# A change to a kernel

A Trainium2 kernel in raw Bass. Each change is traced through the code before it is run; then its result is given, and at the end why.

## The inputs

From the reference program:

~~~python
kernel_name = 'mk_prb_d2_jaxref_r4_4f7185'
~~~

The reference program's inputs, by name, type and shape:

~~~text
L0_attn_x: float32 [16, 512, 256]
L0_attn_Wq: float32 [1024, 256]
L0_attn_Wk: float32 [1024, 256]
L0_attn_Wv: float32 [1024, 256]
L0_attn_Wa: float32 [1024, 256]
L0_attn_ba: float32 [1024]
L0_attn_Wb: float32 [16, 256]
L0_attn_bb: float32 [16]
L0_attn_Wg: float32 [1024, 256]
L0_attn_Wo: float32 [256, 1024]
L0_attn_qcw: float32 [1024, 1, 4]
L0_attn_qcb: float32 [1024]
L0_attn_kcw: float32 [1024, 1, 4]
L0_attn_kcb: float32 [1024]
L0_attn_vcw: float32 [1024, 1, 4]
L0_attn_vcb: float32 [1024]
L0_attn_ln_w: float32 [64]
L0_attn_ln_b: float32 [64]
L0_ffn_W_base: float32 [256, 256]
L0_ffn_b_base: float32 [256]
L0_ffn_gate_W: float32 [10, 256]
L0_ffn_gate_b: float32 [10]
L0_ffn_lora_down: float32 [10, 4, 256]
L0_ffn_lora_up: float32 [10, 256, 4]
L1_attn_w_qkv: float32 [256, 768]
L1_attn_b_qkv: float32 [768]
L1_attn_w_out: float32 [256, 256]
L1_attn_b_out: float32 [256]
L1_ffn_kernel: float32 [256, 256]
L1_ffn_bias: float32 [256]
L1_ffn_a: float32 [256, 16]
L1_ffn_b: float32 [16, 256]
~~~

## The kernel

This version passes the check below. Parts that the changes do not touch are left out, as marked.

~~~python
import numpy as np
import concourse.bass as bass
from concourse import mybir
from contextlib import ExitStack
B, T, HID = 16, 512, 256
H, DK, DV, TAPS = 16, 64, 64, 4
HD = H * DV
C = 16
GB = 8
GROUPS = B // GB
P = GB * C
STEPS = (T // C) * GROUPS
HP = H // 2
MT = 3 * HD // 128
ROW = DV + C
SLOT = DV + 2 * C
E, R = 10, 4
ER = E * R
EPS = 1e-5
F1_USES, F2_USES = 4, 4
F_USES = F1_USES + F2_USES
def front1_use(s):
    return 0 if isinstance(s, int) and s == 0 else F_USES * s - F2_USES
def front2_use(s):
    return F_USES * s + (F2_USES if isinstance(s, int) and s == STEPS - 1 else F_USES)
F_BANKS = 2
CONV_BANKS = MT // 4
CONV_OPS = MT * (TAPS - 1)
VALUES_SCALED = 1
SHARED_FROM = 11
FIRST_SHARES = (0, 1, 2)
LAST_SHARES = tuple(range(SHARED_FROM, C))
SHARED = FIRST_SHARES + LAST_SHARES
SHARES = [(r, t) for r in LAST_SHARES for t in range(r, C)]
DOT_BLOCKS = ((0, 4), (4, 9), (9, 15))
SOLVE_OPS = len(DOT_BLOCKS) + C + 3 * (C - 1) + 1
def solved(r):
    return 1 + 4 * r + 1 + min(max(r - 1, 0), len(DOT_BLOCKS) - 1)
ADDS_BEFORE, ADDS_PER_ROW = 2, 2
TAP_GROUPS = CONV_BANKS * (TAPS - 1)
DECAY_OPS = C + 1
def accumulated(r):
    return DECAY_OPS + 1 + sum(2 if t in SHARED else 3 for t in range(r + 1))
POOL_OPS = accumulated(C - 1)
RSQRT_STEPS = 3
NORM_OPS = 6 + 2 * RSQRT_STEPS
H1, D1 = 16, 16
NT = T // 128
PARTS = 3
PAIRS = [(q, k) for q in range(PARTS) for k in range(PARTS - q)]
ROWS = D1 * len(PAIRS)
QK_TILES = 2 * H1 // 8
RSQRT_MAGIC = float(0x5F3759DF)
ROUND = 1.5 * 2.0 ** 23
f32 = mybir.dt.float32
bf16 = mybir.dt.bfloat16
i32 = mybir.dt.int32
u32 = mybir.dt.uint32
ALU = mybir.AluOpType
ACT = mybir.ActivationFunctionType
AX = mybir.AxisListType
def due(value):
    return not isinstance(value, int) or value > 0
def held(engine, passed):
    engine.sem_inc(passed, 1)
def rsqrt_ops(nc, y, v, t, link):
    link(nc.vector.tensor_scalar(t.bitcast(i32), v.bitcast(i32), 1, None, ALU.logical_shift_right))
    link(nc.vector.tensor_scalar(y.bitcast(i32), t.bitcast(i32), -1.0, RSQRT_MAGIC, ALU.mult, ALU.add))
    for _ in range(3):
        link(nc.vector.tensor_tensor(t, y, y, ALU.mult))
        link(nc.vector.tensor_tensor(t, t, v, ALU.mult))
        link(nc.vector.tensor_scalar(t, t, -0.5, 1.5, ALU.mult, ALU.add))
        link(nc.vector.tensor_tensor(y, y, t, ALU.mult))
def dma_of(sems, n, g, ahead, each=16):
    return sems[(g + ahead) % GROUPS], each * (n + (g + ahead) // GROUPS + 1)
def slot_loop(nc, engine, slot, first, last, loop):
    for s in range(first, loop[0]):
        slot(s, (s - s % 2) // 2, s % 2, s, s)
    with nc.Fori(0, (loop[1] - loop[0] + 1) // 2, engines=[engine.engine], hint_back_edge=True) as i:
        for g in range(2):
            slot(2 * i + (loop[0] + g), i + loop[0] // 2, g, loop[0], loop[1])
    for s in range(loop[1] + 1, last + 1):
        slot(s, (s - s % 2) // 2, s % 2, s, s)
def layer0_recurrence(nc, ins, o_dram):
    def dram(name, shape):
        return nc.dram_tensor(name, shape, f32).ap()
    prod_dram = [dram(f"prod_dram{g}", [GB * 4, P, ROW]) for g in range(GROUPS)]
    v_dram = [dram(f"v_dram{g}", [C, GB, H, DV]) for g in range(GROUPS)]
    a_dram = [dram(f"a_dram{g}", [C, GB, H, DV]) for g in range(GROUPS)]
    beta_dram = [dram(f"beta_dram{g}", [GB, H, C]) for g in range(GROUPS)]
    upd_dram = [dram(f"upd_dram{g}", [GB, H, C, DV]) for g in range(GROUPS)]
    decay_dram = [dram(f"decay_dram{g}", [2, GB * HP, DV]) for g in range(GROUPS)]
    x = ins["L0_attn_x"]
    with ExitStack() as ctx:
        def sb(name, shape, dt=f32):
            return ctx.enter_context(nc.sbuf_tensor(name, shape, dt))
        def ps(name, shape):
            return ctx.enter_context(nc.psum_tensor(name, shape, f32))
        def sem(name):
            return ctx.enter_context(nc.semaphore(name))
        ident = sb("ident", [128, 128])
        ones = sb("ones", [1, 128])
        wqkv = sb("wqkv", [128, 2, 3 * HD])
        wa = sb("wa", [128, 2, HD])
        wbeta = sb("wbeta", [128, 2, H])
        ba = sb("ba", [1, HD])
        bb = sb("bb", [H, 1])
        conv_w = sb("conv_w", [128, MT, TAPS])
        conv_b = sb("conv_b", [128, MT])
        xt = sb("xt", [P, HID])
        xn = sb("xn", [P, HID])
        xnT = sb("xnT", [128, 2, 2, P])
        y = sb("y", [128, MT, GB, TAPS - 1 + C])
        halo = sb("halo", [128, 2, MT, GB, TAPS - 1])
        z = sb("z", [128, 2 * HP, P])
        bt = sb("bt", [H, P])
        vt = sb("vt", [P, HD])
        at = sb("at", [P, HD])
        st = [sb(f"st{g}", [128, GB, HP, SLOT]) for g in range(GROUPS)]
        decay_or_prod = sb("decay_or_prod", [128, GB * HP * DV])
        db = decay_or_prod[:].rearrange("p (m i) -> p m i", i=DV)
        prod = decay_or_prod[:, 0:GB * 4 * ROW].rearrange("p (b c) -> p b c", b=GB)
        kp = sb("kp", [128, C, ROW])
        qp = sb("qp", [128, 2, C, ROW])
        vb = sb("vb", [128, 2, C, DV])
        ab = sb("ab", [128, 2, C, DV])
# ... lines 127 to 132 left out
        kt = sb("kt", [P, 2, HD])
        xd = sb("xd", [P, H, 2, DV])
# ... lines 135 to 138 left out
        d_bank = [ps(f"d_bank{i}", [128, 512]) for i in range(2)]
# ... lines 140 to 157 left out
        d_filled, d_freed = sem("d_filled"), sem("d_freed")
# ... lines 159 to 161 left out
        halo_done, bneg_done = sem("halo_done"), sem("bneg_done")
        a_wr, beta_wr, v_wr, p_wr, qp_in, kp_in, vb_in, ab_in, nb_in, upd_wr, xd_in, dec_wr, db_in, o_wr = (
            [sem(f"{name}{g}") for g in range(GROUPS)] for name in
            ("a_wr", "beta_wr", "v_wr", "p_wr", "qp_in", "kp_in", "vb_in", "ab_in", "nb_in", "upd_wr", "xd_in",
             "dec_wr", "db_in", "o_wr"))
        solve_chain, pool_chain = sem("solve_chain"), sem("pool_chain")
        decayed, shares_done = sem("decayed"), sem("shares_done")
        rows_in = sem("rows_in")
        sp_passed, pool_passed, pe_passed, dve_passed = map(sem, ("sp_passed", "pool_passed", "pe_passed", "dve_passed"))
        FIRST, LOOP, LAST = -2, (4, STEPS - 5), STEPS
        block = ctx.enter_context(nc.Block())
        def valid(lo, hi):
            return 0 <= lo and hi < STEPS
        def updates(lo, hi):
            return 0 <= lo and hi < STEPS - GROUPS
        @block.sync
        def _(sp):
            for tile, src in (
                (wqkv[:], ins["wqkv"].rearrange("(k p) n -> p k n", p=128)),
                (wa[:], ins["wa"].rearrange("(k p) n -> p k n", p=128)),
                (wbeta[:], ins["wbeta"].rearrange("(k p) n -> p k n", p=128)),
                (ba[:], ins["L0_attn_ba"].rearrange("(a n) -> a n", a=1)),
                (bb[:], ins["L0_attn_bb"].rearrange("(n a) -> n a", a=1)),
                (conv_w[:], ins["conv_w"]),
                (conv_b[:], ins["conv_b"]),
            ):
                sp.dma_start(tile, src).then_inc(consts_in, 16)
            def load_x(n, g):
                src = x[GB * g:GB * g + GB].rearrange("b (n t) c -> n b t c", t=C)
                sp.dma_start(xt[:], src[bass.ds(n, 1)]).then_inc(x_in[g], 16)
            def slot(s, n, g, lo, hi):
                o = 1 - g
                if valid(lo + 2, hi + 2):
                    if due(s + 2):
                        sp.wait_ge(xn_ready, s + 2)
                    held(sp, sp_passed)
                    load_x(n + 1, g)
                if updates(lo - 1, hi - 1):
                    t = s - 1
                    sp.wait_ge(solve_chain, SOLVE_OPS * (t + 1))
                    held(sp, sp_passed)
                    if due(dma_of(xd_in, n, g, -3, 16 * GB)[1]):
                        sp.wait_ge(*dma_of(xd_in, n, g, -3, 16 * GB))
                        held(sp, sp_passed)
                    sp.dma_start(upd_dram[o].rearrange("b h t i -> (b h) (t i)"), eb[:]).then_inc(upd_wr[o], 16)
                if valid(lo, hi):
                    src = prod_dram[g].rearrange("m (h k r) c -> (m h) k r c", h=4, k=2)
                    sp.wait_ge(*dma_of(p_wr, n, g, 0))
                    held(sp, sp_passed)
                    if due(SOLVE_OPS * s):
                        sp.wait_ge(solve_chain, SOLVE_OPS * s)
                        held(sp, sp_passed)
                    sp.dma_start(kp[:], src[:, 0]).then_inc(kp_in[g], 16)
                if updates(lo - 1, hi - 1):
                    t = s - 1
                    sp.wait_ge(*dma_of(upd_wr, n, g, -1))
                    held(sp, sp_passed)
                    if due(8 * t):
                        sp.wait_ge(d_filled, 8 * t)
                        held(sp, sp_passed)
# ... lines 222 to 238 stand in the diff
                        sp.wait_ge(pool_chain, POOL_OPS * (t - 1))
                        held(sp, sp_passed)
                    sp.wait_ge(*dma_of(v_wr, n, g, 1))
                    held(sp, sp_passed)
                    sp.dma_start(vb[:, o], v_dram[o].rearrange("t b h i -> (b h) t i")).then_inc(vb_in[o], 16)
                    sp.wait_ge(*dma_of(a_wr, n, g, 1))
                    held(sp, sp_passed)
                    sp.dma_start(ab[:, o], a_dram[o].rearrange("t b h i -> (b h) t i")).then_inc(ab_in[o], 16)
                    sp.wait_ge(*dma_of(beta_wr, n, g, 1))
                    held(sp, sp_passed)
                    sp.dma_start(nb[:, o], beta_dram[o].rearrange("b h t -> (b h) t")).then_inc(nb_in[o], 16)
                if updates(lo, hi):
                    sp.wait_ge(pool_chain, POOL_OPS * s + DECAY_OPS)
                    held(sp, sp_passed)
                    if due(dma_of(db_in, n, g, -2, 32)[1]):
                        sp.wait_ge(*dma_of(db_in, n, g, -2, 32))
                        held(sp, sp_passed)
                    sp.dma_start(decay_dram[g].rearrange("two m i -> m two i"), acb[:]).then_inc(dec_wr[g], 16)
                if valid(lo - 1, hi - 1):
                    t = s - 1
                    sp.wait_ge(pool_chain, POOL_OPS * (t + 1))
                    held(sp, sp_passed)
                    dst = o_dram.rearrange("(n t) b h i -> n t b h i", t=C)[:, :, GB * o:GB * o + GB]
                    sp.dma_start(dst[bass.ds(n - 1 + g, 1)].rearrange("o t b h i -> (o b h) t i"), qp[:, o, :, 0:DV]).then_inc(o_wr[o], 16)
                if lo == LAST:
                    for g in range(GROUPS):
                        sp.wait_ge(o_wr[g], 16 * STEPS // GROUPS)
            slot_loop(nc, sp, slot, FIRST, LAST, LOOP)
        @block.gpsimd
        def _(pool):
            nc.gpsimd.memset(ident[:], 0.0).then_inc(ident_done, 1)
            pool.wait_ge(ident_done, 1)
            nc.gpsimd.affine_select(out=ident[:], in_=ident[:], compare_op=ALU.not_equal, fill=1.0, base=0,
                                    pattern=[[-1, 128]], channel_multiplier=1).then_inc(ident_done, 1)
            pool.wait_ge(init_done, 1)
            def slot(s, n, g, lo, hi):
                if not valid(lo, hi):
                    return
                base, made = POOL_OPS * s, [0]
                def link(ins, back=0):
                    made[0] += 1
                    ins.then_inc(pool_chain, 1)
                    pool.wait_ge(pool_chain, base + made[0] - back)
                pool.wait_ge(*dma_of(nb_in, n, g, 0))
                pool.wait_ge(*dma_of(ab_in, n, g, 0))
                if updates(lo - 1, hi - 1):
                    pool.wait_ge(*dma_of(upd_wr, n, g, -1))
                if due(SOLVE_OPS * s):
                    pool.wait_ge(solve_chain, SOLVE_OPS * s)
                pool.wait_ge(*dma_of(vb_in, n, g, 0))
                held(pool, pool_passed)
                link(nc.gpsimd.tensor_tensor(vb[:, g], vb[:, g], nb[:, g].unsqueeze(2).to_broadcast([128, C, DV]), ALU.mult), 1)
                held(pool, pool_passed)
                link(nc.gpsimd.tensor_copy(eb[:, C - 2, :], ab[:, g, C - 1, :]))
                for r in range(C - 3, -1, -1):
                    link(nc.gpsimd.tensor_tensor(eb[:, r, :], eb[:, r + 1, :], ab[:, g, r + 1, :], ALU.mult))
                if updates(lo - 1, hi - 1):
                    pool.wait_ge(*dma_of(dec_wr, n, g, -1))
                link(nc.gpsimd.tensor_tensor(acb[:], eb[:, 0, :], ab[:, g, 0, :], ALU.mult))
                held(pool, pool_passed)
                link(nc.gpsimd.memset(eb[:, C - 1, :], 1.0))
                pool.wait_ge(*dma_of(qp_in, n, g, 0))
                for r in range(C):
                    q = qp[:, g, r:C, 0:DV]
                    w = C - r
                    shared = r in SHARED
                    link(nc.gpsimd.tensor_tensor(q, q, ab[:, g, r:r + 1, :].to_broadcast([128, w, DV]), ALU.mult), 0 if shared else 1)
                    if shared:
                        pool.wait_ge(shares_done, len(SHARED) * s + SHARED.index(r) + 1)
                        link(nc.gpsimd.tensor_tensor(q, q, shares_of(r), ALU.add))
                        continue
                    pool.wait_ge(solve_chain, SOLVE_OPS * s + solved(r))
                    link(nc.gpsimd.tensor_tensor(
                        pt2[:, 0:w], qp[:, g, r:C, DV + r:DV + r + 1].to_broadcast([128, w, DV]),
                        vb[:, g, r:r + 1, :].to_broadcast([128, w, DV]), ALU.mult))
                    link(nc.gpsimd.tensor_tensor(q, q, pt2[:, 0:w], ALU.add))
                assert made[0] == POOL_OPS
            slot_loop(nc, pool, slot, FIRST, LAST, LOOP)
        @block.tensor
        def _(pe):
            pe.wait_ge(consts_in, 16 * 7)
            pe.wait_ge(ident_done, 2)
            pe.wait_ge(init_done, 1)
            def use(first, k):
                if due(first + k - F_BANKS + 1):
                    pe.wait_ge(f_freed, first + k - F_BANKS + 1)
                return f_bank[k % F_BANKS]
            def update(s, n, g, banks):
                if banks[0] == 0:
# ... lines 328 to 340 stand in the diff
            def front2(s, n, g):
                for j in range(4):
                    bank = use(front2_use(s), j)
                    pe.wait_ge(silu_done, CONV_BANKS * s + j + 3)
                    for i in range(4):
                        mm = nc.tensor.transpose(bank[:, 128 * i:128 * i + 128], z[:, 4 * j + i, :], ident[:])
                    mm.then_inc(f_filled, 1)
            def products(s, n, g):
                if due(8 * (s - 1)):
                    pe.wait_ge(d_freed, 8 * (s - 1))
                pe.wait_ge(silu_done, CONV_BANKS * (s + 1))
                pe.wait_ge(keys_placed, s + 1)
                for b in range(GB):
                    if due(8 * s + b - 1):
                        pe.wait_ge(p_freed, 8 * s + b - 1)
                    held(pe, pe_passed)
                    for hq in range(4):
                        for hpo in range(2):
                            for par in range(2):
                                at_ = 32 * (2 * hpo + par)
                                slot_ = st[g][64 * par:64 * par + 64, b, 2 * hq + hpo, :]
                                mm = nc.tensor.matmul(p_bank[b % 2][at_:at_ + 32, ROW * hq:ROW * hq + ROW],
                                                      slot_[:, DV:DV + 2 * C], slot_[:, 0:ROW], start=True, stop=True)
                    mm.then_inc(p_filled, 1)
            def gates(s, g):
                bank = use(front1_use(s), 0)
                pe.wait_ge(xn_ready, s + 1)
                for k in range(2):
                    mm = nc.tensor.transpose(bank[:, 128 * k:128 * k + 128], xn[:, 128 * k:128 * k + 128], ident[:])
                mm.then_inc(f_filled, 1)
                pe.wait_ge(f_freed, front1_use(s) + 1)
                for j in range(2):
                    bank = use(front1_use(s), 1 + j)
                    for k in range(2):
                        nc.tensor.matmul(bank[:], xnT[:, g, k, :], wa[:, k, 512 * j:512 * j + 512], start=k == 0, stop=False)
                    nc.tensor.matmul(bank[:], ones[:], ba[:, 512 * j:512 * j + 512], start=False, stop=True).then_inc(f_filled, 1)
            def betas(s, g):
                bank = use(front1_use(s), 3)
                for k in range(2):
                    mm = nc.tensor.matmul(bank[0:H, 0:P], wbeta[:, k, :], xnT[:, g, k, :], start=k == 0, stop=k == 1)
                mm.then_inc(f_filled, 1)
            def project(s, g, j):
                if j < 2:
                    if due(8 * s):
                        pe.wait_ge(p_freed, 8 * s)
                elif j < 4:
                    if due(SOLVE_OPS * (s - 1)):
                        pe.wait_ge(solve_chain, SOLVE_OPS * (s - 1))
                else:
                    pe.wait_ge(silu_done, CONV_BANKS * s + j - 3)
                held(pe, pe_passed)
                bank = conv_bank(j)
                for i in range(4):
                    m = 4 * j + i
                    for k in range(2):
                        mm = nc.tensor.matmul(bank[:, 128 * i:128 * i + 128], wqkv[:, k, 128 * m:128 * m + 128],
                                              xnT[:, g, k, :], start=k == 0, stop=k == 1)
                mm.then_inc(c_filled, 1)
            def slot(s, n, g, lo, hi):
                if valid(lo + 1, hi + 1):
                    for j in range(2, CONV_BANKS):
                        project(s + 1, 1 - g, j)
                if updates(lo - 1, hi - 1):
                    update(s - 1, n - 1 + g, 1 - g, (0, 1))
                if valid(lo + 2, hi + 2):
                    gates(s + 2, g)
                if updates(lo - 1, hi - 1):
                    update(s - 1, n - 1 + g, 1 - g, (2, 3, 4, 5, 6, 7))
                if valid(lo + 2, hi + 2):
                    betas(s + 2, g)
                if valid(lo + 1, hi + 1):
                    front2(s + 1, n + g, 1 - g)
                    products(s + 1, n + g, 1 - g)
                if valid(lo + 2, hi + 2):
                    for j in range(2):
                        project(s + 2, g, j)
            slot_loop(nc, pe, slot, FIRST, LAST, LOOP)
        @block.scalar
        def _(act):
            act.wait_ge(consts_in, 16 * 7)
            act.wait_ge(init_done, 1)
            def filled(first, k):
                act.wait_ge(f_filled, first + k + 1)
                return f_bank[k % F_BANKS]
            def evict(s, g, j):
                act.wait_ge(c_filled, CONV_BANKS * s + j + 1)
                bank = conv_bank(j)
                now = bank.rearrange("p (m b t) -> p m b t", m=4, b=GB)
                nc.scalar.activation(halo[:, g, 4 * j:4 * j + 4], now[:, :, :, C - TAPS + 1:], ACT.Copy)
                nc.scalar.activation(y[:, 4 * j:4 * j + 4, :, TAPS - 1:], now, ACT.Copy).then_inc(y_copied, 1)
                act.wait_ge(y_copied, CONV_BANKS * s + j + 1)
                for i in range(4):
                    m = 4 * j + i
                    last = nc.scalar.activation(bank[:, 128 * i:128 * i + 128], bank[:, 128 * i:128 * i + 128], ACT.Identity,
                                                bias=conv_b[:, m:m + 1], scale=conv_w[:, m, TAPS - 1:TAPS])
                last.then_inc(z_started, 1)
            def silu(s, g, j):
                act.wait_ge(conv_chain, CONV_OPS * s + CONV_OPS // CONV_BANKS * (j + 1))
                if j == 0 and due(8 * (s - 1)):
                    act.wait_ge(p_filled, 8 * (s - 1))
                if j == 2 and due(s):
                    act.wait_ge(f_filled, front2_use(s - 1) + F2_USES)
                bank = conv_bank(j)
                if j < 2:
                    nc.scalar.activation(st[g][:, :, 4 * j:4 * j + 4, DV + C:DV + 2 * C],
                                         bank.rearrange("p (h b t) -> p b h t", h=4, b=GB), ACT.Silu).then_inc(silu_done, 1)
                else:
                    nc.scalar.activation(z[:, 4 * j - 8:4 * j - 4, :], bank.rearrange("p (h t) -> p h t", h=4),
                                         ACT.Silu).then_inc(silu_done, 1)
            def place_keys(s, g):
                act.wait_ge(silu_done, CONV_BANKS * s + 4)
                if due(8 * (s - 1)):
                    act.wait_ge(p_filled, 8 * (s - 1))
                nc.scalar.activation(st[g][:, :, :, DV:DV + C], z[:, 0:HP, :].rearrange("p h (b t) -> p b h t", b=GB),
                                     ACT.Copy, scale=float(DK) ** -0.5).then_inc(keys_placed, 1)
            def front2(s, n, g):
                if due(8 * (s - 1)):
                    act.wait_ge(d_filled, 8 * (s - 1))
                if due(dma_of(v_wr, n, g, -1)[1]):
                    act.wait_ge(*dma_of(v_wr, n, g, -1))
                for j in range(4):
                    bank = filled(front2_use(s), j)
                    dst = kt[:, g] if j < 2 else vt
                    nc.scalar.activation(dst[:, 512 * (j % 2):512 * (j % 2) + 512], bank[:], ACT.Copy,
                                         scale=float(DK) ** -0.5 if j < 2 else 1.0).then_inc(f_freed, 1)
                act.wait_ge(f_freed, front2_use(s) + F2_USES)
                if due(dma_of(vb_in, n, g, -2)[1]):
                    act.wait_ge(*dma_of(vb_in, n, g, -2))
                act.dma_start(v_dram[g].rearrange("t b h i -> b t (h i)"), vt[:]).then_inc(v_wr[g], 16)
            def seed_rows(s, n, g, front):
                act.wait_ge(*dma_of(kp_in, n, g, 0))
# ... lines 472 to 476 left out
            def shares(s, n, g, tokens):
                for r in tokens:
                    act.wait_ge(solve_chain, SOLVE_OPS * s + solved(r))
                    if r == 0:
                        act.wait_ge(*dma_of(qp_in, n, g, 0))
# ... lines 482 to 486 left out
                    for t in range(r, C):
                        last = nc.scalar.activation(shares_of(r)[:, t - r], vb[:, g, r, :], ACT.Copy,
                                                    scale=qp[:, g, t, DV + r:DV + r + 1])
                    last.then_inc(shares_done, 1)
            def products(s, n, g):
                if due(dma_of(p_wr, n, g, -1)[1]):
                    act.wait_ge(*dma_of(p_wr, n, g, -1))
                for b in range(GB):
# ... lines 495 to 497 left out
                if due(dma_of(qp_in, n, g, -2)[1]):
                    act.wait_ge(*dma_of(qp_in, n, g, -2))
# ... lines 500 to 520 left out
            def betas(s, n, g):
# ... lines 522 to 526 left out
                nc.scalar.activation(bt[:], bt[:], ACT.Copy, scale=-1.0).then_inc(bneg_done, 1)
                act.wait_ge(bneg_done, s + 1)
                if due(dma_of(nb_in, n, g, -2)[1]):
                    act.wait_ge(*dma_of(nb_in, n, g, -2))
                act.dma_start(beta_dram[g].rearrange("b h t -> h b t"), bt[:].rearrange("h (b t) -> h b t", b=GB)).then_inc(beta_wr[g], 16)
            def slot(s, n, g, lo, hi):
                if valid(lo + 1, hi + 1):
                    for j in range(2, CONV_BANKS):
                        evict(s + 1, 1 - g, j)
                        silu(s + 1, 1 - g, j - 2)
                if valid(lo + 2, hi + 2):
                    transposed(s + 2, g)
                if valid(lo + 1, hi + 1):
                    silu(s + 1, 1 - g, CONV_BANKS - 2)
                if valid(lo, hi):
                    seed_rows(s, n, g, valid(lo + 1, hi + 1))
                if valid(lo + 1, hi + 1):
                    silu(s + 1, 1 - g, CONV_BANKS - 1)
                    place_keys(s + 1, 1 - g)
                if valid(lo + 2, hi + 2):
                    gates(s + 2, n + 1, g)
                if valid(lo, hi):
                    shares(s, n, g, FIRST_SHARES)
                if valid(lo + 2, hi + 2):
                    betas(s + 2, n + 1, g)
                if valid(lo + 1, hi + 1):
                    front2(s + 1, n + g, 1 - g)
                    products(s + 1, n + g, 1 - g)
                if valid(lo + 2, hi + 2):
                    left(s + 2, g)
                    for j in range(2):
                        evict(s + 2, g, j)
                if valid(lo, hi):
                    shares(s, n, g, LAST_SHARES)
            slot_loop(nc, act, slot, FIRST, LAST, LOOP)
        @block.vector
        def _(dve):
            for g in range(2):
                nc.vector.memset(st[g][:, :, :, 0:DV], 0.0)
            nc.vector.memset(xd[:], 0.0)
            nc.vector.memset(ones[:], 1.0)
            nc.vector.memset(halo[:], 0.0).then_inc(init_done, 1)
            dve.wait_ge(consts_in, 16 * 7)
            dve.wait_ge(init_done, 1)
            def conv(s, k):
                j, tap = k // (TAPS - 1), k % (TAPS - 1)
                if tap == 0:
                    dve.wait_ge(z_started, CONV_BANKS * s + j + 1)
                for i in range(4):
                    m = 4 * j + i
                    if tap:
                        dve.wait_ge(conv_chain, CONV_OPS * s + 4 * k + i - 3)
                    zz = conv_bank(j)[:, 128 * i:128 * i + 128].rearrange("p (b t) -> p b t", b=GB)
                    nc.vector.scalar_tensor_tensor(
                        out=zz, in0=y[:, m, :, tap:tap + C], scalar=conv_w[:, m, tap:tap + 1], in1=zz,
                        op0=ALU.mult, op1=ALU.add).then_inc(conv_chain, 1)
            def decay(s, n, g):
                dve.wait_ge(*dma_of(db_in, n, g, 0, 32))
                dve.wait_ge(p_filled, 8 * (s + 1))
                sv = st[g][:, :, :, 0:DV]
# ... lines 587 to 598 stand in the diff
                def link(ins):
                    made[0] += 1
                    ins.then_inc(norm_chain, 1)
                    meanwhile()
                    dve.wait_ge(norm_chain, base + made[0])
                dve.wait_ge(x_in[g], 16 * (n + 1))
                link(nc.vector.bn_stats(bst[:], xt[:]))
                held(dve, dve_passed)
                link(nc.vector.bn_aggr(mv[:], bst[:]))
                link(nc.vector.tensor_scalar(var[:], mv[:, 1:2], EPS, None, ALU.add))
                link(nc.vector.tensor_scalar(mhalf[:], mv[:, 1:2], EPS, -0.5, ALU.add, ALU.mult))
                link(nc.vector.tensor_scalar(rstmp[:].bitcast(i32), var[:].bitcast(i32), 1, None, ALU.logical_shift_right))
                link(nc.vector.tensor_scalar(rs[:].bitcast(i32), rstmp[:].bitcast(i32), -1.0, RSQRT_MAGIC, ALU.mult, ALU.add))
                for _ in range(RSQRT_STEPS):
                    link(nc.vector.tensor_scalar(rstmp[:], rs[:], rs[:], mhalf[:], ALU.mult, ALU.mult))
                    link(nc.vector.tensor_scalar(rs[:], rstmp[:], 1.5, rs[:], ALU.add, ALU.mult))
                if due(s):
                    dve.wait_ge(f_filled, front1_use(s - 1) + 1)
                nc.vector.tensor_scalar(xn[:], xt[:], mv[:, 0:1], rs[:], ALU.subtract, ALU.mult).then_inc(xn_ready, 1)
            def solve(s, n, g, update):
                adds = ADDS_BEFORE
                base, made = SOLVE_OPS * s, [0]
                def link(ins, back=0):
                    made[0] += 1
                    ins.then_inc(solve_chain, 1)
                    dve.wait_ge(solve_chain, base + made[0] - back)
                dve.wait_ge(*dma_of(qp_in, n, g, 0))
                dve.wait_ge(*dma_of(kp_in, n, g, 0))
                dve.wait_ge(*dma_of(vb_in, n, g, 0))
                dve.wait_ge(*dma_of(ab_in, n, g, 0))
                dve.wait_ge(*dma_of(nb_in, n, g, 0))
                def dots_of(i):
                    first, end = DOT_BLOCKS[i]
                    return rows_bank[:, i, 0:(C - 1 - first) * (end - first)].rearrange("p (t r) -> p t r", r=end - first)
                def place_dots(i, back):
                    first, end = DOT_BLOCKS[i]
                    link(nc.vector.tensor_copy(dots_of(i), kp[:, first + 1:C, DV + first:DV + end]), back)
                dve.wait_ge(pool_chain, POOL_OPS * s + VALUES_SCALED)
                dve.wait_ge(rows_in, s + 1)
                place_dots(0, 1)
                for r in range(C):
                    w = C - 1 - r
                    rows = rows_bank[:, r + 1:C, :]
                    if 1 < r <= len(DOT_BLOCKS):
                        place_dots(r - 1, 1)
                    reached = kp[:, 0, 0:DV] if r == 0 else rows_bank[:, r, :]
                    link(nc.vector.scalar_tensor_tensor(out=vb[:, g, r, :], in0=reached, scalar=nb[:, g, r:r + 1], in1=vb[:, g, r, :],
                                                        op0=ALU.mult, op1=ALU.subtract), 1)
                    if w:
                        i, (first, end) = next((i, b) for i, b in enumerate(DOT_BLOCKS) if b[0] <= r < b[1])
                        column = dots_of(i)[:, r - first:, r - first:r - first + 1]
                        link(nc.vector.tensor_tensor(rows, rows, ab[:, g, r:r + 1, :].to_broadcast([128, w, DV]), ALU.mult), 1)
                        link(nc.vector.tensor_tensor(
                            t2[:, 0:w], column.to_broadcast([128, w, DV]),
                            vb[:, g, r:r + 1, :].to_broadcast([128, w, DV]), ALU.mult))
                        link(nc.vector.tensor_tensor(rows, rows, t2[:, 0:w], ALU.add))
                    for u in range(adds, min(adds + ADDS_PER_ROW, 8)):
                        if update:
                            state(s - 1, 1 - g, u)
                        adds += 1
# ... lines 659 to 662 left out
            def slot(s, n, g, lo, hi):
                update, front = updates(lo - 1, hi - 1), valid(lo + 1, hi + 1)
# ... lines 665 to 672 left out
                if valid(lo + 2, hi + 2):
# ... lines 674 to 676 left out
                if update:
                    decay(s - 1, n - 1 + g, 1 - g)
                if update:
                    for u in range(ADDS_BEFORE):
                        state(s - 1, 1 - g, u)
                if valid(lo, hi):
                    solve(s, n, g, update)
# ... lines 684 to 727 left out
        self.before = [0] * WORK_BANKS if not attention else [first[k] + full[k] * b for k in range(WORK_BANKS)]
    def count(self, name):
        bank, n = self.place[name]
# ... lines 731 to 738 left out
def layer0_end_and_layer1(nc, ins, o_dram, out):
    x = ins["L0_attn_x"]
    part_dram = [nc.dram_tensor(f"part_dram{m}", [PARTS, D1, 8, T], bf16).ap() for m in range(QK_TILES)]
    with ExitStack() as ctx:
# ... lines 743 to 846 left out
        sp_passed, pe_passed, dve_passed = map(sem, ("sp_passed2", "pe_passed2", "dve_passed2"))
# ... lines 848 to 857 left out
        def _(sp):
# ... lines 859 to 877 left out
            for tile, src in loads:
                sp.dma_start(tile, src).then_inc(consts_in, 16)
            def write_parts(m, done):
                sp.wait_ge(parts_ready, done + m + 1)
                held(sp, sp_passed)
                for c in range(PARTS):
                    sp.dma_start(part_dram[m][c].rearrange("d h t -> h d t"), parts[:, m, c, :]).then_inc(part_wr[m], 16)
            def read_stack(m, b):
                sp.wait_ge(part_wr[m], 16 * PARTS * (b + 2))
                held(sp, sp_passed)
                h = 8 * (m // 2)
                row_ = 0
                for runs in (PARTS, PARTS - 1, 1):
                    rows = slice(row_, row_ + D1 * runs)
                    if m % 2 == 0:
                        src = part_dram[m][PARTS - runs:PARTS - runs + 1].to_broadcast([runs, D1, 8, T])
                        sp.dma_start(qs[rows, h:h + 8, :], src).then_inc(stack_in[m], 16)
# ... lines 895 to 897 left out
            def body(b, turn, attention, tiles_, more):
                def load(bt, j):
                    if due(NT * bt + j - 1):
                        sp.wait_ge(xn2_chain, x1_stats(bt, j - 2))
                    held(sp, sp_passed)
# ... lines 903 to 943 left out
        def _(pe):
# ... lines 945 to 950 left out
            for k in range(2):
                mm = nc.tensor.matmul(w_bank[2][:, HID * k:HID * k + HID], aT[:, 128 * k:128 * k + 128], bmat[:], start=True, stop=True)
            mm.then_inc(init_pe, 1)
            pe.wait_ge(init_done, 1)
            def body(b, turn, attention, tiles_, more):
# ... lines 956 to 973 left out
                def maxima(j):
                    pe.wait_ge(nmax_ready, NT * b + j + 1)
                    for i in range(4):
                        bank, filled = place("max", j, i)
                        pe.wait_ge(*freed_before("max", j, i))
                        for t in range(NT):
                            mm = nc.tensor.matmul(bank[ROWS:ROWS + PARTS, 128 * t:128 * t + 128], npart[:, 4 * t + i, :], ident_b[:],
                                                  start=True, stop=True, tile_position=(0, ROWS))
                        mm.then_inc(filled, 1)
                def context(j, kt):
                    pe.wait_ge(e_freed, HALVES * (NT * b + j) + 2 * kt + 2)
                    if kt == 0 and due(NT * b + j):
                        pe.wait_ge(oa_done, NT * b + j)
                    for i in range(4):
                        mm = nc.tensor.matmul(o_bank[32 * i:32 * i + 32, :], v[:, kt, 4 * j + i, :], pt[:, kt % 2, i, :],
                                              start=kt == 0, stop=kt == NT - 1, tile_position=(0, 32 * i))
                    mm.then_inc(pv_done, 1)
                def exponents(j, half):
                    kt, pr = half // 2, half % 2
                    if kt:
                        pe.wait_ge(e_freed, HALVES * (NT * b + j) + half - 1)
                    for i in (2 * pr, 2 * pr + 1):
                        h = 4 * j + i
                        mm = nc.tensor.matmul(e_bank[pr][:, i % 2, :], ks[0:ROWS + PARTS, h, 128 * kt:128 * kt + 128],
                                              qs[0:ROWS + PARTS, h, :], start=True, stop=True)
                    mm.then_inc(e_filled, 1)
                def heads(j):
# ... lines 1001 to 1003 left out
                    for t in range(NT):
                        mm = nc.tensor.transpose(bank[:, 128 * t:128 * t + 128], oa[:, 128 * t:128 * t + 128], ident[:])
                    mm.then_inc(filled, 1)
                def tile_rows(j):
# ... lines 1008 to 1011 left out
                    for k in range(2):
                        mm = nc.tensor.transpose(bank[:, 128 * k:128 * k + 128], xn[:, 128 * k:128 * k + 128], ident[:])
                    mm.then_inc(filled, 1)
                def gates(j):
                    pe.wait_ge(*emptied("xn", j))
                    for h in range(2):
# ... lines 1018 to 1020 left out
                        for k in range(2):
                            mm = nc.tensor.matmul(bank[:], xnT[:, k, :], wg[:, k, 512 * h:512 * h + 512], start=k == 0, stop=k == 1)
                        mm.then_inc(filled, 1)
# ... lines 1024 to 1028 left out
                def gated(j):
# ... lines 1030 to 1032 left out
                    held(pe, pe_passed)
                    nc.tensor.transpose(bank[0:ER, 0:128], hw[:], ident[:]).then_inc(filled, 1)
                    pe.wait_ge(og_done, NT * bt + j + 1)
                    for h in range(2):
                        bank, filled = place("og", j, h)
                        pe.wait_ge(*freed_before("og", j, h))
                        for i in range(4):
                            m = 4 * h + i
                            mm = nc.tensor.transpose(bank[:, 128 * i:128 * i + 128], ot[:, j % 2, 2 * m:2 * m + 2, :].rearrange("p h i -> p (h i)"), ident[:])
                        mm.then_inc(filled, 1)
                def new_rows(j):
# ... lines 1044 to 1049 left out
                    for h in range(2):
                        pe.wait_ge(*emptied("og", j, h))
                        for m in range(4 * h, 4 * h + 4):
                            mm = nc.tensor.matmul(bank[:, 0:HID], ogT[:, m, :], wo[:, m, :], start=False, stop=m == HP - 1)
                    mm.then_inc(filled, 1)
                def project(use, t):
# ... lines 1056 to 1058 left out
                    for i in range(2):
                        for k in range(2):
                            mm = nc.tensor.matmul(bank[:, HID * i:HID * i + HID], xn2T[:, k, 128 * (2 * t + i):128 * (2 * t + i) + 128],
                                                  w[:, k, :], start=k == 0, stop=k == 1)
                    mm.then_inc(filled, 1)
# ... lines 1064 to 1097 left out
                if tiles_:
                    pe.wait_ge(xn2_ready, NT * (b + 2))
                    for k in range(2):
                        bank, filled = place("xn2", k)
                        pe.wait_ge(*freed_before("xn2", k))
                        for t in range(NT):
                            mm = nc.tensor.transpose(bank[:, 128 * t:128 * t + 128], xn2[:, t, 128 * k:128 * k + 128], ident[:])
                        mm.then_inc(filled, 1)
                    for k in range(2):
                        pe.wait_ge(*emptied("xn2", k))
                    for m in range(QK_TILES):
                        bank, filled = place("qk", m)
                        pe.wait_ge(*freed_before("qk", m))
                        for k in range(2):
                            mm = nc.tensor.matmul(bank[:], wqk[:, k, m, :], xn2T[:, k, :], start=k == 0, stop=k == 1)
                        mm.then_inc(filled, 1)
                if attention:
                    pe.wait_ge(joined, NT * (b + 1))
                    for t in range(NT // 2):
                        bank, filled = place("joined", t)
                        pe.wait_ge(*freed_before("joined", t))
                        for i in range(2):
                            for k in range(2):
                                mm = nc.tensor.transpose(bank[:, 256 * i + 128 * k:256 * i + 128 * k + 128],
                                                         ao[:, 2 * t + i].rearrange("p h d -> p (h d)")[:, 128 * k:128 * k + 128], ident[:])
                        mm.then_inc(filled, 1)
                    for t in range(NT):
# ... lines 1125 to 1127 left out
                        for k in range(2):
                            mm = nc.tensor.matmul(bank[:, 0:HID], aoT[:, k, 128 * t:128 * t + 128], w_out[:, k, :], start=k == 0, stop=k == 1)
                        mm.then_inc(filled, 1)
            turns(nc, pe, body)
        @block.scalar
        def _(act):
            act.wait_ge(init_done, 1)
            def body(b, turn, attention, tiles_, more):
# ... lines 1136 to 1147 left out
                def exponentials(j, half):
                    kt, pr = half // 2, half % 2
                    act.wait_ge(e_filled, HALVES * (NT * b + j) + half + 1)
                    if kt >= 2:
                        act.wait_ge(pv_done, NT * (NT * b + j) + kt - 1)
                    nc.scalar.activation(pt[:, kt % 2, 2 * pr:2 * pr + 2], e_bank[pr][:], ACT.Exp, scale=float(D1) ** -0.5).then_inc(e_freed, 1)
# ... lines 1154 to 1169 left out
                def norm_heads(j, quarter):
# ... lines 1171 to 1173 left out
                    for h in range(4 * quarter, 4 * quarter + 4):
                        last = nc.scalar.activation(o[:, h, :], o[:, h, :], ACT.Identity, bias=nmr[:, h:h + 1], scale=rs[:, h + 1:h + 2])
                    if quarter == 3:
                        last.then_inc(normed, 1)
# ... lines 1178 to 1241 left out
        def _(dve):
# ... lines 1243 to 1283 left out
            def body(b, turn, attention, tiles_, more):
# ... lines 1285 to 1323 left out
                def stats(bt, j):
# ... lines 1325 to 1330 left out
                    held(dve, dve_passed)
# ... lines 1332 to 1334 left out
                    for h in range(H):
                        last = nc.vector.bn_stats(bst[:, h, :], ot[:, j % 2, h, :])
                    link(last)
# ... lines 1338 to 1346 left out
                def experts(j):
# ... lines 1348 to 1350 left out
                    held(dve, dve_passed)
                    link(nc.vector.max(top[:], lh[:, 0:E]))
                    held(dve, dve_passed)
# ... lines 1354 to 1372 left out
                def new_rows(j):
# ... lines 1374 to 1382 left out
                    held(dve, dve_passed)
# ... lines 1384 to 1493 left out
~~~

## The check

Each version is built for the chip and then run in the instruction-level simulator with its race detector on. The run must end, and the outputs must be finite and agree with the reference within bounds. A version can fail by a data race, a semaphore race, a deadlock, NaN or inf, wrong values, a read of memory that it has not written, or a refusal by the build. The simulator fills memory that was never written with NaN and refuses most reads of bytes that still belong to an earlier tile.

## Change 1, to the kernel above

~~~diff
--- before.py
+++ after.py
@@ -222,17 +222,17 @@
                     for b in range(GB):
                         sp.dma_start(xd[C * b:C * b + C, :, b % 2, :],
                                      upd_dram[o][b].rearrange("h t i -> t h i")).then_inc(xd_in[o], 16)
-                if valid(lo, hi):
-                    if due(dma_of(o_wr, n, g, -2)[1]):
-                        sp.wait_ge(*dma_of(o_wr, n, g, -2))
-                        held(sp, sp_passed)
-                    sp.dma_start(qp[:, g], src[:, 1]).then_inc(qp_in[g], 16)
                 if updates(lo - 1, hi - 1):
                     sp.wait_ge(*dma_of(dec_wr, n, g, -1))
                     held(sp, sp_passed)
                     for par in range(2):
                         rows = decay_dram[o][par:par + 1].to_broadcast([64, GB * HP, DV])
                         sp.dma_start(db[64 * par:64 * par + 64], rows).then_inc(db_in[o], 16)
+                if valid(lo, hi):
+                    if due(dma_of(o_wr, n, g, -2)[1]):
+                        sp.wait_ge(*dma_of(o_wr, n, g, -2))
+                        held(sp, sp_passed)
+                    sp.dma_start(qp[:, g], src[:, 1]).then_inc(qp_in[g], 16)
                 if valid(lo + 1, hi + 1):
                     t = s + 1
                     if due(POOL_OPS * (t - 1)):
@@ -328,13 +328,12 @@
                     pe.wait_ge(f_freed, front2_use(s) + 2)
                     pe.wait_ge(*dma_of(xd_in, n, g, 0, 16 * GB))
                 for u in banks:
-                    q, hh = u // 2, u % 2
                     if due(8 * s + u - 1):
                         pe.wait_ge(d_freed, 8 * s + u - 1)
-                    for k in range(4):
+                    for q in range(4):
                         for par in range(2):
-                            h = 2 * (4 * hh + k) + par
-                            mm = nc.tensor.matmul(d_bank[u % 2][64 * par:64 * par + 64, 128 * k:128 * k + 128],
+                            h = 2 * u + par
+                            mm = nc.tensor.matmul(d_bank[u % 2][64 * par:64 * par + 64, 128 * q:128 * q + 128],
                                                   kt[32 * q:32 * q + 32, g, DK * h:DK * h + DK],
                                                   xd[32 * q:32 * q + 32, h, :, :], start=True, stop=True)
                     mm.then_inc(d_filled, 1)
@@ -587,12 +586,11 @@
                 nc.vector.tensor_tensor(sv.rearrange("p b h i -> p (b h) i"), sv.rearrange("p b h i -> p (b h) i"), db[:],
                                         ALU.mult).then_inc(decayed, 1)
             def state(s, g, u):
-                q, hh = u // 2, u % 2
                 if u == 0:
                     dve.wait_ge(decayed, s + 1)
                 dve.wait_ge(d_filled, 8 * s + u + 1)
-                part = st[g][:, 2 * q:2 * q + 2, 4 * hh:4 * hh + 4, 0:DV]
-                nc.vector.tensor_tensor(part, d_bank[u % 2][:].rearrange("p (h b i) -> p b h i", h=4, b=2), part,
+                part = st[g][:, :, u, 0:DV]
+                nc.vector.tensor_tensor(part, d_bank[u % 2][:].rearrange("p (b i) -> p b i", b=GB), part,
                                         ALU.add).then_inc(d_freed, 1)
             def norm(s, n, g, meanwhile):
                 base, made = NORM_OPS * s, [0]
~~~

### Trace

1. The hunks in order.
- Sync queue: the `qp[:, g]` load with its `o_wr` wait moves behind the `dec_wr` wait and the two `db` loads. Touched: `qp`, `db`, `prod_dram`, `decay_dram`, `qp_in`, `db_in`.
- `update` on TensorE: bank use `u` formerly meant (row block `q`, half `hh`); now it means head pair `u`, and `q` runs over column blocks. Touched: `d_bank[u % 2]`, `kt`, `xd`, `d_filled`.
- `state` on VectorE: `part` becomes `st[g][:, :, u, 0:DV]`, with the bank read as `(b i)`. Touched: `st`, `d_bank`, `d_freed`.

2. Can the sync move deadlock? In slot s=6 (g=0), the `db` loads wait `dma_of(dec_wr, n, g, -1)`, the decay write of step 5. The queue issued that in slot 5, after `pool_chain` reached `POOL_OPS * s + DECAY_OPS` for s=5. It does not need the step 6 `qp` load. The `qp` load then waits `o_wr` of step 4, also issued in slot 5. Both producers precede the waits, so there is no cycle.

3. Does the earlier `db` write overtake readers of the shared bytes? `db` and `prod` alias `decay_or_prod`. The step 6 product DMA reads `prod`; the still earlier `sp.wait_ge(*dma_of(p_wr, n, g, 0))` before the `kp` load covers its completion. The moved `o_wr` wait concerns `qp`, not these bytes. Whether the ScalarE fills of `prod` wait for `decayed` lies in left-out, unchanged lines. The later `qp` load still reads `prod_dram[g]`, whose rewrite follows the `qp_in` wait at distance -2. Pool and VectorE keep their own `qp_in` waits. The move closes.

4. Index coverage. For u=0, heads are 0 and 1; for u=3, 6 and 7; for u=7, 14 and 15. All 16 heads appear once. For q=0, columns 0:128 hold batches 0 and 1; q=1 gives 128:256 with batches 2 and 3; q=3 gives 384:512 with batches 6 and 7. The `xd` load puts batch b at partitions `16*b` and half `b % 2`, so column block q is ordered as batches 2q, 2q+1. `rearrange("p (b i) -> p b i", b=GB)` reads 8 × 64 = 512 values in that order. `part` is [128, 8, 64] for head pair u, with parity on the partition halves. The arithmetic agrees.

5. Counts. `mm.then_inc(d_filled, 1)` still fires once per u, after eight matmuls. For s=0, u=2 waits `d_freed` ≥ 1, and the last, u=7, waits ≥ 6. `state` waits `8*s+u+1` and raises `d_freed` once. The two-bank rotation is unchanged. Every matmul has `start=True, stop=True`; clearing written-bits in a bank does not damage finished columns, since nothing accumulates.

6. Do the eight matmuls inside one bank stay on one row tile? Operands are `kt[32 * q:32 * q + 32, ...]` and `xd[32 * q:32 * q + 32, ...]`, K=32, M=64. Take s=0, u=0, par=0. q=0 runs rows 0-31 into bank 0, partitions 0-63, columns 0:128. q=1 runs rows 32-63 into the same bank and partitions, columns 128:256. q=2 and q=3 add rows 64-95 and 96-127. Four row tiles write the same bank and quadrants.

7. What orders them? The `d_freed` wait is outside the q loop, and the increment follows all eight. No wait lies between q=0 and q=1. Queue order starts and completes matmuls in program order, but it does not stop overlap: the Trainium skill's TensorE page says differing row groups run concurrently, starting about 4 ns apart. Its PSUM page says different row tiles must not access one bank at the same time, and that disjoint columns in one bank × quadrant still collide; the measured error appears at four or more fp32 columns per matmul. Here each writes 128.

8. Was this present before? In the old loop q = u // 2 was fixed for a bank fill, so all eight matmuls shared one row tile. Crossing to u=2 in bank 0 required `d_freed` ≥ 1, which follows `d_filled` ≥ 1. `products` also keeps row halves apart: par=0 writes quadrants 0 and 2, par=1 writes 1 and 3, through `at_ = 32 * (2 * hpo + par)`. The new loop has neither separation, and the suspicion stands.

9. VectorE neighbours. Adds for u=0 and u=1 touch different head-pair columns of `st`, and `decayed` is awaited at u=0. The PSUM read is fp32 with one PSUM input and an SBUF output, which is legal. No second fault appears.

10. Weighing: the sync move, indices and counts hold, so neither wrong values nor a hang is expected first. The fault met first is in the first `update`, on every fill of `d_bank`: four row tiles write one bank × quadrant with nothing ordering them. The forecast is a PSUM bank conflict reported as a data race. The remaining doubt is whether the simulator's detector models conflicts between row tiles.

Verdict before the run: it fails with a data race (chance of passing: 15 in 100).

### Result

The version failed with a data race.

~~~text
PsumBankConflict: PSUM bank conflict (core 0): PE WRITE(d_bank0) and the earlier PE WRITE(d_bank0) both use PSUM bank 4, partitions 0-31, and nothing orders them: the earlier instruction is PE instruction #463 and engine PE is only synchronized with PE instructions through #446. PSUM collision: two Tensor Engine matmuls from different row tiles (stationary operands at SBUF partitions 0 and 32, tiling mode 32x64) write the same PSUM bank quadrant (partitions 0-63 and 0-63) without ordering. The PE array runs different row tiles of one tiling mode concurrently; on trn2 this is NRT error 1004 (PSUM_COLLISION) at 4 or more fp32 columns per matmul and silently wrong sums at 1-2 columns.
Prior Instruction I-2854 :  PE Matmult wait:S[xd_in0]>=128 out=[dt.float32@d_bank0_set:[[512, 64], [1, 128]]] in=[dt.float32@xd_set:[[2048, 32], [1, 128]], dt.float32@kt_set:[[2048, 32], [1, 64]]] start_tensor_calc=True stop_tensor_calc=True tile_size=(32, 64) tile_position=(0, 0) 
Current Instruction I-2856 :  PE Matmult out=[dt.float32@d_bank0_set+128:[[512, 64], [1, 128]]] in=[dt.float32@xd_set+65536:[[2048, 32], [1, 128]], dt.float32@kt_set+65536:[[2048, 32], [1, 64]]] start_tensor_calc=True stop_tensor_calc=True tile_size=(32, 64) tile_position=(32, 0) 
~~~

## Trying a fix

Steps 6 to 8 found it: I-2854 (`q` 0, SBUF partition 0) and I-2856 (`q` 1, partition 32) write `d_bank0`, bank 4, unordered. The new `for q in range(4)` needs a completion wait between row blocks; regrouping banks would undo the head-pair layout.

~~~diff
--- before.py
+++ after.py
@@ -157,4 +157,5 @@
         p_filled, p_freed = sem("p_filled"), sem("p_freed")
         d_filled, d_freed = sem("d_filled"), sem("d_freed")
+        d_rows = sem("d_rows")
         c_filled, y_copied, z_started = sem("c_filled"), sem("y_copied"), sem("z_started")
         keys_placed = sem("keys_placed")
@@ -337,4 +338,7 @@
                                                   kt[32 * q:32 * q + 32, g, DK * h:DK * h + DK],
                                                   xd[32 * q:32 * q + 32, h, :, :], start=True, stop=True)
+                        if q < 3:
+                            mm.then_inc(d_rows, 1)
+                            pe.wait_ge(d_rows, 24 * s + 3 * u + q + 1)
                     mm.then_inc(d_filled, 1)
             def front2(s, n, g):
~~~

Each row block's second matmul raises `d_rows`, and TensorE waits for it before the next block, so one row tile at a time writes the bank. Three increments per fill and 24 per step match `24 * s + 3 * u + q + 1`, and each is awaited before the next. `d_filled` keeps its eight counts. The risks are one more semaphore, more wait values in the loop, and a fault of the moved `qp` load in left-out lines; they look small. Chance of passing: 87 in 100.

The patched version passed the check.

The pass confirms that the waits on `d_rows` remove the reported conflict, though the patched version was not run on a chip. The patch cures the fault: within a fill, each row block's matmuls complete before the next block starts. It keeps the head-pair layout and gives up the overlap of the four row tiles inside a fill. The moved `qp` load passed with the rest; no run tested that hunk alone.

## Why change 1 failed

The rule is on the Trainium skill's PSUM page: TensorE matmuls from different row tiles may not write one bank quadrant at the same time, and software has to order them. Before the change, `q = u // 2` gave a bank fill one row tile, and the `d_freed` wait put the bank's previous `state` add before its next fill. For a chip, the page gives error 1004 at this width.

The trace in hindsight. The forecast was right, and steps 6 to 8 decided it.

Step 3 left the order of the `prod` accesses to left-out lines; the patched version passed with the sync move in place, which shows no fault there but does not test that move alone. Step 10 doubted that the checker models row-tile conflicts; the message settles that it does. Step 9 named no second fault, and the patched version's pass showed none.

To carry over. When a change to a TensorE loop makes the operands' start partition vary within one PSUM bank fill, list the row tile, bank and output quadrants of each matmul. Different row tiles of one tiling mode on one bank quadrant need a wait or an explicit drain between them, even at disjoint columns.
